# Mamba scan phase: dt·B·u products moved to double-buffered PSUM, with single PSUM banks for the B and C broadcasts and for the y accumulator

A Trainium2 kernel in raw Bass, reviewed for correctness before it was run.

## The reference

~~~python
import numpy as np
import jax
import jax.numpy as jnp
def _softmax(x, axis=-1):
    return jax.nn.softmax(x, axis=axis)
def _gelu(x):
    return jax.nn.gelu(x, approximate=True)
def _silu(x):
    return jax.nn.silu(x)
def _sigmoid(x):
    return jax.nn.sigmoid(x)
def _layernorm(x, axis=-1, eps=1e-05):
    m = jnp.mean(x, axis=axis, keepdims=True)
    v = jnp.var(x, axis=axis, keepdims=True)
    return (x - m) / jnp.sqrt(v + eps)
def _scatter_add(tgt, idx, src, axis=0):
    return tgt.at[idx].add(src)
def _segment_sum(src, seg, n):
    return jax.ops.segment_sum(src, seg, n)
kernel_name = 'mk_macaron_d1_jaxref_r8_437aff'
def setup_inputs(seed: int=0):
    np.random.seed(seed)
    _w = jnp.asarray
    def _L0_attn_setup():
        import jax, jax.numpy as jnp
        import numpy as np
        B, S, H = (1, 256, 128)
        INTER, K, DST, DTR = (256, 4, 16, 64)
        def _ssm(dA, dBu, C):
            xs = (jnp.moveaxis(dA, 1, 0), jnp.moveaxis(dBu, 1, 0), jnp.moveaxis(C, 1, 0))
            state0 = jnp.zeros(dA.shape[:1] + dA.shape[2:], dA.dtype)
            def step(state, inp):
                Ai, dBui, Ci = inp
                state = Ai * state + dBui
                y = jnp.einsum('bhd,bd->bh', state, Ci)
                return (state, y)
            _, ys = jax.lax.scan(step, state0, xs)
            return jnp.moveaxis(ys, 0, 1)
        key = jax.random.key(seed)
        ks = jax.random.split(key, 10)
        sc = 0.02
        return {'x': jax.random.normal(ks[0], (B, S, H), jnp.float32), 'W_in': jax.random.normal(ks[1], (H, 2 * INTER), jnp.float32) * sc, 'conv_w': jax.random.normal(ks[2], (K, 1, INTER), jnp.float32) * sc, 'conv_b': jax.random.normal(ks[3], (INTER,), jnp.float32) * sc, 'W_x': jax.random.normal(ks[4], (INTER, DTR + 2 * DST), jnp.float32) * sc, 'W_dt': jax.random.normal(ks[5], (DTR, INTER), jnp.float32) * sc, 'b_dt': jax.random.normal(ks[6], (INTER,), jnp.float32) * sc, 'A_log': jax.random.normal(ks[7], (INTER, DST), jnp.float32) * sc, 'D': jax.random.normal(ks[8], (INTER,), jnp.float32) * sc, 'W_out': jax.random.normal(ks[9], (INTER, H), jnp.float32) * sc}
    _L0_attn_in = _L0_attn_setup()
    def _L0_ffn_setup():
        import jax, jax.numpy as jnp
        import numpy as np
        D = 128
        H = 512
        E = 64
        K = 3
        B, S = (2, 256)
        C = 64
        key = jax.random.key(seed)
        ks = jax.random.split(key, 6)
        s = 0.02
        return {'x': jax.random.normal(ks[0], (B, S, D), jnp.float32), 'gate_w': jax.random.normal(ks[1], (D, E), jnp.float32) * s, 'gate_b': jnp.zeros((E,), jnp.float32), 'w1': jax.random.normal(ks[2], (E, D, H), jnp.float32) * s, 'b1': jnp.zeros((E, H), jnp.float32), 'w2': jax.random.normal(ks[3], (E, H, D), jnp.float32) * s, 'b2': jnp.zeros((E, D), jnp.float32)}
    _L0_ffn_in = _L0_ffn_setup()
    _d = {'L0_attn_x': _L0_attn_in['x'], 'L0_attn_W_in': _L0_attn_in['W_in'], 'L0_attn_conv_w': _L0_attn_in['conv_w'], 'L0_attn_conv_b': _L0_attn_in['conv_b'], 'L0_attn_W_x': _L0_attn_in['W_x'], 'L0_attn_W_dt': _L0_attn_in['W_dt'], 'L0_attn_b_dt': _L0_attn_in['b_dt'], 'L0_attn_A_log': _L0_attn_in['A_log'], 'L0_attn_D': _L0_attn_in['D'], 'L0_attn_W_out': _L0_attn_in['W_out'], 'L0_ffn_gate_w': _L0_ffn_in['gate_w'], 'L0_ffn_gate_b': _L0_ffn_in['gate_b'], 'L0_ffn_w1': _L0_ffn_in['w1'], 'L0_ffn_b1': _L0_ffn_in['b1'], 'L0_ffn_w2': _L0_ffn_in['w2'], 'L0_ffn_b2': _L0_ffn_in['b2']}
    _x0 = _d['L0_attn_x']
    _d['L0_attn_x'] = jax.random.normal(jax.random.fold_in(jax.random.key(seed), 1), (16, 256, 128), dtype=_x0.dtype)
    del _x0
    return _d
def reference(L0_attn_x, L0_attn_W_in, L0_attn_conv_w, L0_attn_conv_b, L0_attn_W_x, L0_attn_W_dt, L0_attn_b_dt, L0_attn_A_log, L0_attn_D, L0_attn_W_out, L0_ffn_gate_w, L0_ffn_gate_b, L0_ffn_w1, L0_ffn_b1, L0_ffn_w2, L0_ffn_b2):
    def _L0_attn_ref(x, W_in, conv_w, conv_b, W_x, W_dt, b_dt, A_log, D, W_out):
        import jax, jax.numpy as jnp
        import numpy as np
        B, S, H = (1, 256, 128)
        INTER, K, DST, DTR = (256, 4, 16, 64)
        def _ssm(dA, dBu, C):
            xs = (jnp.moveaxis(dA, 1, 0), jnp.moveaxis(dBu, 1, 0), jnp.moveaxis(C, 1, 0))
            state0 = jnp.zeros(dA.shape[:1] + dA.shape[2:], dA.dtype)
            def step(state, inp):
                Ai, dBui, Ci = inp
                state = Ai * state + dBui
                y = jnp.einsum('bhd,bd->bh', state, Ci)
                return (state, y)
            _, ys = jax.lax.scan(step, state0, xs)
            return jnp.moveaxis(ys, 0, 1)
        proj = x @ W_in
        raw, gate = jnp.split(proj, 2, axis=-1)
        conv = jax.lax.conv_general_dilated(raw, conv_w, window_strides=(1,), padding=[(K - 1, 0)], dimension_numbers=('NWC', 'WIO', 'NWC'), feature_group_count=INTER)
        h = jax.nn.silu(conv + conv_b)
        ssm_p = h @ W_x
        ts, Bmat, C = jnp.split(ssm_p, [DTR, DTR + DST], axis=-1)
        dt = jax.nn.softplus(ts @ W_dt + b_dt)
        A = -jnp.exp(A_log)
        dA = jnp.exp(dt[..., None] * A)
        dBu = dt[..., None] * Bmat[:, :, None, :] * h[..., None]
        y = _ssm(dA, dBu, C)
        y = y + h * D
        y = y * jax.nn.silu(gate)
        return y @ W_out
    def _L0_ffn_ref(x, gate_w, gate_b, w1, b1, w2, b2):
        import jax, jax.numpy as jnp
        import numpy as np
        D = 128
        H = 512
        E = 64
        K = 3
        B, S = (2, 256)
        C = 64
        xf = x.reshape(-1, D)
        T = xf.shape[0]
        logits = xf @ gate_w + gate_b
        top_l, top_i = jax.lax.top_k(logits, K)
        gates = jax.nn.softmax(top_l, axis=-1)
        fe = top_i.reshape(-1)
        fg = gates.reshape(-1)
        tok = jnp.repeat(jnp.arange(T), K)
        oh = jax.nn.one_hot(fe, E, dtype=jnp.int32)
        pos = (jnp.cumsum(oh, axis=0) * oh).sum(-1) - 1
        valid = pos < C
        buf = jnp.zeros((E, C, D), x.dtype).at[fe, pos].set(xf[tok], mode='drop')
        h = jax.nn.gelu(jnp.einsum('ecd,edh->ech', buf, w1) + b1[:, None, :], approximate=False)
        y = jnp.einsum('ech,ehd->ecd', h, w2) + b2[:, None, :]
        rows = y[fe, jnp.minimum(pos, C - 1)] * (fg * valid.astype(x.dtype))[:, None]
        out = jnp.zeros_like(xf).at[tok].add(rows)
        return out.reshape(x.shape)
    x = L0_attn_x
    x = x + 0.5 * _L0_ffn_ref(_layernorm(x, axis=-1), L0_ffn_gate_w, L0_ffn_gate_b, L0_ffn_w1, L0_ffn_b1, L0_ffn_w2, L0_ffn_b2)
    x = x + _L0_attn_ref(_layernorm(x, axis=-1), L0_attn_W_in, L0_attn_conv_w, L0_attn_conv_b, L0_attn_W_x, L0_attn_W_dt, L0_attn_b_dt, L0_attn_A_log, L0_attn_D, L0_attn_W_out)
    x = x + 0.5 * _L0_ffn_ref(_layernorm(x, axis=-1), L0_ffn_gate_w, L0_ffn_gate_b, L0_ffn_w1, L0_ffn_b1, L0_ffn_w2, L0_ffn_b2)
    return x
_drawn_inputs = setup_inputs
def setup_inputs(seed=0):
    import zlib
    import numpy as np
    out = dict(_drawn_inputs(seed))
    spreads = {'L0_ffn_gate_b': (0.0, 0.1), 'L0_ffn_b1': (0.0, 0.8), 'L0_ffn_b2': (0.0, 0.1)}
    factors = {'L0_attn_W_in': 8.0,
     'L0_attn_conv_w': 8.0,
     'L0_attn_conv_b': 8.0,
     'L0_attn_W_x': 8.0,
     'L0_attn_b_dt': 8.0,
     'L0_attn_A_log': 8.0,
     'L0_attn_D': 8.0,
     'L0_attn_W_out': 8.0,
     'L0_ffn_w1': 3.287,
     'L0_ffn_w2': 2.974}
    for name, (base, spread) in spreads.items():
        noise = np.random.default_rng([zlib.crc32(name.encode()), seed]).standard_normal(out[name].shape)
        drawn = base * np.exp(spread * noise) if base else spread * noise
        out[name] = jnp.asarray(drawn.astype(out[name].dtype))
    for name, factor in factors.items():
        out[name] = (out[name] * factor).astype(out[name].dtype)
    return out
~~~

## The kernel before

This version passed the check below.

Parts that the change does not touch are left out, as marked.

~~~python
import concourse.bass as bass
from concourse import mybir
from contextlib import ExitStack
FP = mybir.dt.float32
BF = mybir.dt.bfloat16
I32 = mybir.dt.int32
U32 = mybir.dt.uint32
ALU = mybir.AluOpType
ACT = mybir.ActivationFunctionType
P = 128
T = 4096
D = 128
NI = T // P
E = 64
CAP = 64
H = 512
HC = H // P
K = 3
PAIRS = E // 2
RING = 8
ROUNDS = PAIRS // RING
BS, SEQ = 16, 256
C2 = 2
NS = 16
DTR = 64
KC = 4
CH = 512
NQ = T // CH
EPS = 1e-5
PIECES = [(0, 4), (4, 8), (8, 16), (16, 24), (24, 32)]
OUT_PIECES = [(0, 8), (8, 16), (16, 24), (24, 28), (28, 32)]
PIECE = [next(q for q, (i0, i1) in enumerate(PIECES) if i0 <= 4 * g < i1) for g in range(8)]
class Sems:
    def __init__(self, ctx, nc, prefix):
        self._c, self._nc, self._p, self._d = ctx, nc, prefix, {}
    def again(self, use, totals):
        return Use(self, use, totals)
    def __call__(self, name):
        if name not in self._d:
            self._d[name] = self._c.enter_context(self._nc.semaphore(f"{self._p}_{name}"))
# ... lines 41 to 48 left out
LN_TOTALS = dict(stats=NI, meanvar=NI, rstd=13, normed=24, normed_act=8, transposed=8, xT=8)
MOE_TOTALS = dict(logits=4, m8=NI, ix8=NI, ixf=1, mdiff=1, gexp=1, gs=3, V=K, marks=2, mask=2, before=1, offset=1,
# ... lines 51 to 53 left out
def macaron(nc, x_in, W_in, conv_w, conv_b, W_x, W_dt, b_dt, A_log, D_w, W_out,
            gate_w, gate_b, w1, b1, w2, b2, out):
    ctx = ExitStack()
    with ctx:
        def sb(name, shape, dt=FP):
            return ctx.enter_context(nc.sbuf_tensor(name, shape, dt))
        xn_dram = [nc.dram_tensor(f"xn_dram{f}", [T, D], FP).ap() for f in range(2)]
        y_dram = [nc.dram_tensor(f"y_dram{f}", [K * T, D], FP).ap() for f in range(2)]
        b2_dram = nc.dram_tensor("b2_dram", [3, E, D], BF).ap()
        X = sb("X", [P, NI, D])
        R1 = sb("R1", [P, 4096])
        R2 = sb("R2", [P, 4096])
        BIG = sb("BIG", [P, 32768])
# ... lines 67 to 110 left out
        XN = R1[:, :].rearrange("p (i d) -> p i d", d=D)
        XT = R2[:, :]
# ... lines 113 to 117 left out
        V = R2[:, 0:3072].bitcast(BF).rearrange("p (k e i) -> p k e i", k=K, i=NI)
# ... lines 119 to 121 left out
        W = BIG[:, B0 + 2048:B0 + 8192].bitcast(BF)\
# ... lines 123 to 125 left out
        hs = [BIG[:, B1 + 512 * u:B1 + 512 * u + 512] for u in range(2)]
        hb = [BIG[:, B1 + 1024 + 512 * u:B1 + 1536 + 512 * u] for u in range(2)]
        hT = [BIG[:, B1 + 2048 + 512 * u:B1 + 2560 + 512 * u].rearrange("p (c n) -> p c n", c=HC)
              for u in range(2)]
        xt = [BIG[:, B1 + 3072 + 128 * u:B1 + 3200 + 128 * u] for u in range(2)]
        yo = [BIG[:, B1 + 3328 + 128 * s:B1 + 3456 + 128 * s] for s in range(RING)]
        b2s = [BIG[0:3, B1 + 4352 + 128 * s:B1 + 4480 + 128 * s].bitcast(BF).rearrange("w (a d) -> w a d", a=2)
               for s in range(RING)]
        B2 = B1 + 4352 + 128 * RING
        iotaE = BIG[:, B2:B2 + 1024].bitcast(BF).rearrange("p (e i) -> p e i", i=NI)
        place = [BIG[:, c:c + 1024].bitcast(BF).rearrange("p (n i) -> p n i", i=NI)
                 for c in (B0, B0 + 1024, B1 + 3072)]
        assert B2 + 1024 <= 32768
        xg = [R1[:, 128 * s:128 * s + 128] for s in range(RING)]
        gdiag = [R2[:, :], BIG[:, B0:B0 + 4096], BIG[:, B0 + 4096:B0 + 8192]]
        YK = BIG[:, 0:K * 4096].rearrange("p (k i d) -> p k i d", k=K, d=D)
        DT, DTU, HH, SG = [BIG[:, 8192 * m:8192 * m + 8192].rearrange("p (h t) -> p h t", h=C2)
                           for m in range(4)]
        cv = BIG[:, 4200:4200 + 2 * C2 * CH].rearrange("p (u h t) -> p u h t", u=2, h=C2)
        ts = R1[0:DTR, 0:2 * CH].rearrange("p (u t) -> p u t", u=2)
        bcr = R1[32:64, 1024:2048].rearrange("p (u t) -> p u t", u=2)
        dA = R1[:, 0:2048].rearrange("p (u h b t) -> p u h b t", u=2, h=C2, b=2)
        prod = R2[:, 0:2048].rearrange("p (u h t) -> p u h t", u=2, h=C2)
        Cs = R2[:, 2048:3072].rearrange("p (u t) -> p u t", u=2)
        AHEAD = 4
        CRED = 2
        ps = ctx.enter_context(nc.psum_tensor("ps", [P, 8, 512], FP))
        L = ps[:, 0:4, :].rearrange("p g (k e) -> p (g k) e", e=E)
        state = [R1[:, 2048:3072], R1[:, 3072:4096], state_more[:, 0, :], state_more[:, 1, :]]
        G = Sems(ctx, nc, "g")
        M = Sems(ctx, nc, "m")
        moe_sems, ln_sems = Sems(ctx, nc, "e"), Sems(ctx, nc, "l")
        F = [moe_sems.again(n, MOE_TOTALS) for n in range(2)]
        LNS = [ln_sems.again(n, LN_TOTALS) for n in range(3)]
        w1v = w1.rearrange("(a j) d h -> j d a h", a=2)
        b2v = b2_dram.rearrange("w (a j) d -> j w a d", a=2)
        w2v = w2.rearrange("(a j) (p c) d -> j p a (c d)", a=2, c=HC)
        def ln_vector(e, S, before_stats=None):
            for g in range(9):
                for i in range(4 * g, 4 * g + 4) if g < 8 else ():
                    if before_stats:
                        before_stats(i)
                    nc.vector.bn_stats(st[:, i, :], X[:, i, :]).then_inc(S("stats"), 1)
                for i in range(4 * g - 4, 4 * g) if g else ():
                    e.wait_ge(*S.at("stats", i + 1))
                    nc.vector.bn_aggr(mv[:, i, :], st[:, i, :]).then_inc(S("meanvar"), 1)
            n = 0
            def step(instruction):
                nonlocal n
                n += 1
# ... lines 176 to 190 left out
            for i in range(NI):
                if i % 4 < 3:
                    nc.vector.tensor_scalar(XN[:, i, :], X[:, i, :], mv[:, i, 0:1], rstd[:, i:i + 1],
                                            ALU.subtract, ALU.mult).then_inc(S("normed"), 1)
        def ln_scalar(e, S):
            e.wait_ge(*S.at("rstd", LN_TOTALS["rstd"]))
# ... lines 197 to 207 left out
        def ln_copy(e, S, g, in_time_order):
# ... lines 209 to 212 left out
            else:
                dst = XT.rearrange("d (i p) -> d i p", i=NI)[:, 4 * g:4 * g + 4, :]
            nc.scalar.activation(dst, src, ACT.Copy).then_inc(S("xT"), 1)
        EARLY = (2, 3)
        def weights(name, f, r, s):
# ... lines 218 to 222 left out
        def moe_sync(e, S, f):
# ... lines 224 to 227 left out
            def load_w2(r, s):
                b, loaded, _ = weights("w2", f, r, s)
                e.dma_start(wbuf[b][:, 1024:2048].rearrange("p (a h) -> p a h", a=2),
                            w2v[bass.ds(RING * r + s, 1)].rearrange("o p a h -> (o p) a h")).then_inc(loaded, 16)
            def load_b2(r, s):
                e.dma_start(b2s[s], b2v[bass.ds(RING * r + s, 1)].rearrange("o w a d -> (o w) a d")).then_inc(G(f"b2_{s}"), 16)
            def reload_w1(j, s, r):
                if not (type(r) is int and r == ROUNDS - 1 and s in EARLY):
# ... lines 236 to 256 left out
            if f == 0:
                for k in range(K):
                    e.dma_start(y_dram[0][k * T:(k + 1) * T, :].rearrange("(p a i) d -> p a (i d)", p=P, a=8),
                                zeros[:, :].unsqueeze(1).broadcast_to([P, 8, 512])).then_inc(S("zeroed"), 16)
            for s in range(2):
                reload_w1(RING + s, s, 1)
# ... lines 263 to 270 left out
        def moe_scalar(e, S, LS, f):
# ... lines 272 to 276 left out
            for k in range(K):
                e.wait_ge(*S.at("V", k + 1))
                nc.scalar.activation(W[:, k, 0], V[:, k], ACT.Copy, scale=high[:, 0:1]).then_inc(S("WH"), 1)
            e.wait_ge(*S.at("mdiff", 1))
            nc.scalar.activation(gate[:, :, :], gate[:, :, :], ACT.Exp).then_inc(S("gexp"), 1)
            def xt_copy(j, s, r):
                e.wait_ge(*S.at("x_psum", j + 1))
                if not (type(j) is int and j < 2):
                    e.wait_ge(*S.at("h_psum", j - 1))
                nc.scalar.activation(xt[s % 2], ps[:, 7 * (s % 2), 0:P], ACT.Copy).then_inc(S("xt"), 1)
            def gelu(j, s, r):
                e.wait_ge(*S.at("hb", j + 1))
# ... lines 289 to 292 left out
            def gate_diagonals(j, s, r):
                if s % 4 == 3:
                    return
                for k in range(K):
                    nc.scalar.activation(gdiag[k][:, bass.ds(P * j, P)], ident[:, :], ACT.Copy,
                                         scale=gate[:, bass.ds(j, 1), k]).then_inc(S("gdiag"), 1)
            nc.scalar.activation(gtmp[:, :], ident[:, 0:1], ACT.Gelu)
            for j in range(3):
# ... lines 301 to 316 left out
        def moe_tensor(e, S, LS, f):
# ... lines 318 to 339 left out
            for i in range(NI):
                nc.tensor.matmul(ps[:, 4, 0:E], earlier[:, :], marks[:, :, i], start=(i == 0), stop=False)
            nc.tensor.matmul(ps[:, 4, 0:E], diag_m[:, :], ones[:, :], start=False, stop=True).then_inc(S("before"), 1)
            e.wait_ge(*S.at("WL", 1))
            for k in range(K):
# ... lines 345 to 361 left out
            def t_in(j, s, r):
                e.wait_ge(G(f"gathered{s}"), 16 * (ROUNDS * f + r + 1))
                if later(j):
                    e.wait_ge(*S.at("xt", j - 1))
                nc.tensor.transpose(ps[:, 7 * (s % 2), 0:P], xg[s], ident[:, :]).then_inc(S("x_psum"), 1)
            def mm1(j, s, r):
                e.wait_ge(*S.at("xt", j + 1))
# ... lines 369 to 417 left out
        def moe_vector(e, S, LS, f, before_stats=None):
# ... lines 419 to 441 left out
            nc.vector.tensor_tensor(W[:, 0, 1], V[:, 0], low[:, 0, :].unsqueeze(1).broadcast_to([P, E, NI]),
                                    ALU.mult).then_inc(S("WL"), 1)
            e.wait_ge(*S.at("before", 1))
            nc.vector.scalar_tensor_tensor(out=marks[:, :, 0], in0=ps[:, 4, 0:E], scalar=float(2 * CAP),
                                           in1=marks[:, :, 0], op0=ALU.min, op1=ALU.add).then_inc(S("offset"), 1)
            e.wait_ge(*S.at("offset", 1))
            e.wait_ge(*S.at("mask", 2))
# ... lines 449 to 455 left out
            for n in range(6):
                e.wait_ge(*S.at("picked", n + 1))
                nc.vector.tensor_tensor(picked[:, :, 0:half], picked[:, :, 0:half], picked[:, :, half:2 * half],
                                        ALU.add).then_inc(S("picked"), 1)
                half //= 2
            e.wait_ge(*S.at("picked", 7))
# ... lines 462 to 469 left out
            nc.vector.scalar_tensor_tensor(out=gate[:, :, :], in0=gate[:, :, :], scalar=0.5,
                                           in1=gsum[:, :].unsqueeze(2).broadcast_to([P, NI, K]),
                                           op0=ALU.mult, op1=ALU.mult).then_inc(S("gs"), 1)
            n = 0
            def dec(instruction):
# ... lines 475 to 484 left out
            nc.vector.tensor_single_scalar(si[:, :], ci[:, :], NI - 1, ALU.bitwise_and).then_inc(S("decode"), 1)
            nc.vector.tensor_scalar(base, high_part, float(NI), float(-NI), ALU.mult, ALU.add).then_inc(S("decode"), 1)
            e.wait_ge(*S.at("decode", 3))
            nc.vector.tensor_tensor(tok, base, si[:, :], ALU.add).then_inc(S("decode"), 1)
            nc.vector.tensor_tensor(k32, low_part, si[:, :], ALU.subtract).then_inc(S("decode"), 1)
            e.wait_ge(*S.at("decode", 4))
# ... lines 491 to 494 left out
            nc.vector.scalar_tensor_tensor(out=row, in0=k32, scalar=float(T // NI), in1=tok,
                                           op0=ALU.mult, op1=ALU.add).then_inc(S("decode"), 1)
            e.wait_ge(*S.at("decode", 8))
            nc.vector.tensor_tensor(row_idx[:, :], row, empty, ALU.add).then_inc(S("decode"), 1)
            def later(j):
                return not (type(j) is int and j < 2)
# ... lines 501 to 505 left out
            def bias1(j, s, r):
# ... lines 507 to 510 left out
                nc.vector.tensor_tensor(hb[s % 2].rearrange("p (c n) -> p c n", n=CAP),
                                        ps[:, 3 + s % 2, :].rearrange("p (c n) -> p c n", n=CAP), bias,
                                        ALU.add).then_inc(S("hb"), 1)
            def y_copy(j, s, r):
                e.wait_ge(*S.at("y_psum", j + 1))
# ... lines 516 to 522 left out
        def moe_residual(e, S, f, g):
            i = 4 * g + 3
            e.wait_ge(G(f"yk{PIECE[g]}"), 16 * K * (f + 1))
            for k in range(K):
                if k:
                    e.wait_ge(*S.at("x4", K * g + k))
                nc.vector.scalar_tensor_tensor(out=X[:, i, :], in0=YK[:, k, i, :], scalar=gate[:, i, k:k + 1],
                                               in1=X[:, i, :], op0=ALU.mult, op1=ALU.add).then_inc(S("x4"), 1)
                if k == 0:
                    e.wait_ge(*S.at("sum", g + 1))
                    t = X[:, 4 * g:4 * g + 3, :].rearrange("p i d -> p (i d)")
                    nc.vector.tensor_tensor(t, t, ps[:, g, 0:3 * D], ALU.add).then_inc(S("x"), 1)
        def moe_residual_ahead(e, S, i):
            if i % 4 == 0:
# ... lines 537 to 542 left out
        def moe_pool(e, S, LS, f):
# ... lines 544 to 550 left out
            for k in range(1, K):
                e.wait_ge(*S.at("V", k + 1))
                nc.gpsimd.tensor_tensor(W[:, k, 1], V[:, k], low[:, k, :].unsqueeze(1).broadcast_to([P, E, NI]),
                                        ALU.mult).then_inc(S("WL_pool"), 1)
            e.wait_ge(*S.at("xn_stored", 16))
            e.wait_ge(*S.at("decode", 6))
            def gather(j):
# ... lines 558 to 560 left out
                nc.gpsimd.indirect_dma_start(
                    xg[s], None, xn_dram[f], bass.IndirectOffsetOnAxis(tok_idx[:, j:j + 1].bitcast(U32), 0),
                    bounds_check=T - 1, oob_is_err=False).then_inc(G(f"gathered{s}"), 16)
            for j in range(RING):
                gather(j)
# ... lines 566 to 570 left out
            for j in range(PAIRS):
                s = j % RING
                e.wait_ge(*S.at("yo", j + 1))
                nc.gpsimd.indirect_dma_start(
                    y_dram[f], bass.IndirectOffsetOnAxis(row_idx[:, j:j + 1].bitcast(U32), 0), yo[s], None,
                    bounds_check=K * T - 1, oob_is_err=False).then_inc(G(f"scattered{s}"), 16)
                if j + RING < PAIRS:
                    gather(j + RING)
        def mamba_tensor(e):
            LS = LNS[1]
# ... lines 581 to 602 left out
                    last = nc.tensor.matmul(ps[0:DTR + 2 * NS, u, :], Wx[:, h, :], HH[:, h, bass.ds(CH * q, CH)],
                                            start=(h == 0), stop=(h == C2 - 1))
                last.then_inc(M("x_psum"), 1)
            def dt_proj(q, u, r):
                e.wait_ge(M("ts"), q + 1 + CRED)
                e.wait_ge(M("z"), q - 2 + CRED + 1)
                for h in range(C2):
                    last = nc.tensor.matmul(ps[:, 2 + 2 * u + h, :], Wdt[:, h * P:(h + 1) * P], ts[:, u, :],
                                            start=True, stop=True)
                last.then_inc(M("dt_psum"), 1)
            e.wait_ge(M("conv"), 2 * (NQ - 1 + CRED))
            x_proj(0, 0, 0)
            x_proj(1, 1, 0)
            e.wait_ge(M("conv"), 2 * (NQ + CRED))
            e.wait_ge(M("sg"), NQ + CRED)
            pipeline(e, 2, NQ // 2, [(0, dt_proj), (2, x_proj)])
            e.wait_ge(M("z"), NQ + CRED)
            e.wait_ge(M("stack"), NQ + CRED)
            e.wait_ge(M("diagD"), C2)
            def spread_b(q, n):
                step = NS * q + n
                e.wait_ge(M("dbu"), step - 2 + CRED + 1)
                nc.tensor.matmul(ps[:, 2 * (n % 2), :], sel[0:96, n:n + 1].broadcast_to([96, P]), stack[0:96, bass.ds(CH * q, CH)],
                                 start=True, stop=True).then_inc(M("b_psum"), 1)
            def spread_c(q, n):
                step = NS * q + n
                e.wait_ge(M("cs"), step - 2 + CRED + 1)
                nc.tensor.matmul(ps[:, 1 + 2 * (n % 2), :], sel[0:96, NS + n:NS + n + 1].broadcast_to([96, P]), stack[0:96, bass.ds(CH * q, CH)],
                                 start=True, stop=True).then_inc(M("c_psum"), 1)
            def chunk(q, u, last_chunk):
                for n in range(NS):
                    for ahead, spread in ((3, spread_c), (4, spread_b)):
                        if n + ahead < NS:
                            spread(q, n + ahead)
                        elif not last_chunk:
                            spread(q + 1, n + ahead - NS)
                    if n == 0:
                        e.wait_ge(M("y"), q - 2 + CRED + 1)
                        for h in range(C2):
                            nc.tensor.matmul(ps[:, 4 + 2 * u + h, :], diagD[:, h, :], HH[:, h, bass.ds(CH * q, CH)],
                                             start=True, stop=False)
                    e.wait_ge(M("prod"), NS * q + n + 1 + AHEAD)
                    for h in range(C2):
                        last = nc.tensor.matmul(ps[:, 4 + 2 * u + h, :], ident[:, :], prod[:, n % 2, h, :],
                                                start=False, stop=(n == NS - 1))
                    last.then_inc(M("summed"), 1)
            for n in range(4):
                spread_b(0, n)
                if n < 3:
                    spread_c(0, n)
            with e.Fori(0, NQ // 2 - 1) as r:
                for u in range(2):
                    chunk(2 * r + u, u, False)
            for u in range(2):
                chunk(NQ - 2 + u, u, u == 1)
            e.wait_ge(M("y"), NQ + CRED)
            for g in range(8):
                if g >= 2:
                    e.wait_ge(M("x"), g - 1)
                for k in range(4):
                    for h in range(C2):
                        lhsT = SG[:, h, :].rearrange("p (q i) -> p i q", i=NI)[:, 4 * g + k, :]
                        last = nc.tensor.matmul(ps[:, g % 2, k * P:(k + 1) * P], lhsT, Wout[:, h, :],
                                                start=(h == 0), stop=(h == C2 - 1))
                last.then_inc(M("o_psum"), 1)
        def mamba_scalar(e):
            LS = LNS[1]
            def own_wait():
                e.sem_inc(M("held"), 1)
            ln_scalar(e, LS)
            for g in range(8):
                ln_copy(e, LS, g, True)
            def last_tap(q, u, r):
                e.wait_ge(M("raw_psum"), q + 1)
                e.wait_ge(M("h"), q - 2 + CRED + 1)
                for h in range(C2):
# ... lines 679 to 686 left out
            def h_silu(q, u, r):
                e.wait_ge(M("conv"), 2 * (q + 1 + CRED))
                own_wait()
                nc.scalar.activation(HH[:, :, bass.ds(CH * q, CH)], cv[:, u, :, :], ACT.Silu).then_inc(M("h"), 1)
            last_tap(0, 0, 0)
            pipeline(e, 2, NQ // 2, [(-1, h_silu), (1, last_tap), (0, gate_silu)])
            h_silu(NQ - 1, 1, NQ // 2 - 1)
            def x_parts(q, u, r):
                e.wait_ge(M("x_psum"), q + 1)
                e.wait_ge(M("dt_psum"), q - 2 + CRED + 1)
                nc.scalar.activation(ts[:, u, :], ps[0:DTR, u, :], ACT.Copy).then_inc(M("ts"), 1)
                nc.scalar.activation(stack[0:32, bass.ds(CH * q, CH)], ps[DTR:DTR + 2 * NS, u, :], ACT.Copy)\
                    .then_inc(M("hi"), 1)
            def mid(q, u, r):
                e.wait_ge(M("rest"), q + 1 + CRED)
                own_wait()
                nc.scalar.activation(stack[32:64, bass.ds(CH * q, CH)], bcr[:, u, :], ACT.Copy).then_inc(M("mid"), 1)
            def exponential(q, u, r):
                e.wait_ge(M("minus_abs"), q + 1)
# ... lines 706 to 711 left out
            pipeline(e, 2, NQ // 2, [(2, x_parts), (0, exponential), (1, mid)])
            e.wait_ge(M("exp"), NQ)
            for q in range(NQ):
                t = DTU[:, :, CH * q:CH * q + CH]
                nc.scalar.activation(t, t, ACT.Ln, bias=1.0).then_inc(M("ln"), 1)
            e.wait_ge(M("stack"), NQ + CRED)
            e.wait_ge(M("dA_zero"), 1)
            with e.Fori(0, NQ) as q:
                for n in range(NS):
                    step = NS * q + n
                    if n == 0:
                        e.wait_ge(M("dt"), q + 1)
                    e.wait_ge(M("scanned"), step - 2 + AHEAD + 1)
                    own_wait()
                    for h in range(C2):
                        nc.scalar.activation(
                            dA[:, n % 2, h, :, 1:SEQ],
                            DT[:, h, bass.ds(CH * q, CH)].rearrange("p (b t) -> p b t", b=2)[:, :, 1:SEQ],
                            ACT.Exp, scale=An[:, h, n:n + 1]).then_inc(M("dA"), 1)
                    e.wait_ge(M("c_psum"), step + 1)
                    e.wait_ge(M("prod"), step - 2 + AHEAD + 1)
                    nc.scalar.activation(Cs[:, n % 2, :], ps[:, 1 + 2 * (n % 2), :], ACT.Copy).then_inc(M("cs"), 1)
        def mamba_vector(e):
            ln_vector(e, LNS[1], lambda i: moe_residual_ahead(e, F[0], i))
            def conv(q, u, r):
                e.wait_ge(M("last_tap"), q + 1)
                for k in range(KC - 1):
                    back = KC - 1 - k
                    for h in range(C2):
                        o = cv[:, u, h, :].rearrange("p (b t) -> p b t", b=2)[:, :, back:]
                        row = ps[:, 2 * u + h, :].rearrange("p (b t) -> p b t", b=2)[:, :, 0:SEQ - back]
                        if k:
                            e.wait_ge(M("tap"), 2 * C2 * q + C2 * (k - 1) + h + 1)
                        nc.vector.scalar_tensor_tensor(out=o, in0=row, scalar=vcol[:, h, k:k + 1], in1=o,
                                                       op0=ALU.mult, op1=ALU.add)\
                            .then_inc(M("tap" if k < KC - 2 else "conv"), 1)
            pipeline(e, 2, NQ // 2, [(0, conv)])
            def rest(q, u, r):
                e.wait_ge(M("hi"), q + 1)
                e.wait_ge(M("stack"), q - 2 + CRED + 1)
                nc.vector.tensor_tensor(bcr[:, u, :], ps[DTR:DTR + 2 * NS, u, :], stack[0:32, bass.ds(CH * q, CH)],
                                        ALU.subtract).then_inc(M("rest"), 1)
            def z(q, u, r):
# ... lines 755 to 757 left out
                                                   vcol[:, h, 5:6], None, ALU.add)
                last.then_inc(M("z"), 1)
            def minus_abs(q, u, r):
                e.wait_ge(M("z"), q + 1 + CRED)
                t = DT[:, :, bass.ds(CH * q, CH)]
                nc.vector.scalar_tensor_tensor(out=DTU[:, :, bass.ds(CH * q, CH)], in0=t, scalar=-1.0, in1=t,
                                               op0=ALU.mult, op1=ALU.min).then_inc(M("minus_abs"), 1)
            e.wait_ge(M("h"), NQ + CRED)
            rest(0, 0, 0)
            z(0, 0, 0)
            rest(1, 1, 0)
            pipeline(e, 2, NQ // 2, [(0, minus_abs), (2, rest), (1, z)])
            def dt(q):
                e.wait_ge(M("ln"), q + 1)
                t = DT[:, :, bass.ds(CH * q, CH)]
                nc.vector.scalar_tensor_tensor(out=t, in0=t, scalar=0.0, in1=DTU[:, :, bass.ds(CH * q, CH)],
                                               op0=ALU.max, op1=ALU.add).then_inc(M("dt"), 1)
            def dtu(q):
                e.wait_ge(M("dt"), q + 1)
                nc.vector.tensor_tensor(DTU[:, :, bass.ds(CH * q, CH)], DT[:, :, bass.ds(CH * q, CH)],
                                        HH[:, :, bass.ds(CH * q, CH)], ALU.mult).then_inc(M("dtu"), 1)
            def y_out(q, u):
                e.wait_ge(M("summed"), NS * q + NS + CRED)
                t = SG[:, :, bass.ds(CH * q, CH)]
                nc.vector.tensor_tensor(t, ps[:, 4 + 2 * u:6 + 2 * u, :], t, ALU.mult).then_inc(M("y"), 1)
            def times_b(q, n):
                step = NS * q + n
                if n == 0:
                    e.wait_ge(M("dtu"), q + 1)
                e.wait_ge(M("b_psum"), step + 1)
                e.wait_ge(M("prod"), step - AHEAD + AHEAD + 1)
                nc.vector.tensor_tensor(state[n % AHEAD].rearrange("p (h t) -> p h t", h=C2),
                                        DTU[:, :, bass.ds(CH * q, CH)],
                                        ps[:, 2 * (n % 2), :].unsqueeze(1).broadcast_to([P, C2, CH]),
                                        ALU.mult).then_inc(M("dbu"), 1)
            def scan(q, n):
                step = NS * q + n
                e.wait_ge(M("dbu"), step + CRED + 1)
                e.wait_ge(M("dA"), 2 * step + 2)
                nc.vector.tensor_tensor_scan(state[n % AHEAD], dA[:, n % 2].rearrange("p h b t -> p (h b t)"),
                                             state[n % AHEAD], 0.0, ALU.mult, ALU.add).then_inc(M("scanned"), 1)
            def chunk(q, u, first, last, first_two=False):
                for n in range(NS):
                    if n < NS - 1:
                        times_b(q, n + 1)
                    elif not last:
                        times_b(q + 1, 0)
                    scan(q, n)
                    if n == 3 and not first:
                        y_out(q - 1, 1 - u)
                    if n == 9 and not first_two and not last:
                        dtu(q + 1)
            for q in range(NQ):
                dt(q)
                if q == NQ - 3:
                    times_b(0, 0)
            for u in range(2):
                chunk(u, u, u == 0, False, True)
            with e.Fori(1, NQ // 2 - 1) as r:
                for u in range(2):
                    chunk(2 * r + u, u, False, False)
            for u in range(2):
                chunk(NQ - 2 + u, u, False, u == 1)
            y_out(NQ - 1, 1)
        def mamba_residual(e, i):
            def add(g):
                e.wait_ge(M("o_psum"), g + 1)
                t = X[:, 4 * g:4 * g + 4, :].rearrange("p i d -> p (i d)")
                nc.vector.tensor_tensor(t, t, ps[:, g % 2, :], ALU.add).then_inc(M("x"), 1)
            if i % 4 == 0:
                if i == 0:
                    add(0)
                if i + 4 < NI:
                    add(i // 4 + 1)
                e.wait_ge(M("x"), i // 4 + 1)
        def mamba_pool(e):
            def lo(q, u, r):
                e.wait_ge(M("mid"), q + 1)
                nc.gpsimd.tensor_tensor(stack[64:96, bass.ds(CH * q, CH)], bcr[:, u, :],
                                        stack[32:64, bass.ds(CH * q, CH)], ALU.subtract).then_inc(M("stack"), 1)
            lo(0, 0, 0)
            pipeline(e, 2, NQ // 2, [(1, lo)])
            e.wait_ge(M("stack"), NQ + CRED)
            e.wait_ge(M("dt_psum"), NQ + CRED)
            nc.gpsimd.memset(dA[:, :, :, :, 0:1], 0.0).then_inc(M("dA_zero"), 1)
            e.wait_ge(M("dA_zero"), 1)
            for q in range(3):
                e.wait_ge(M("dt"), q + 1)
                nc.gpsimd.tensor_tensor(DTU[:, :, CH * q:CH * q + CH], DT[:, :, CH * q:CH * q + CH],
                                        HH[:, :, CH * q:CH * q + CH], ALU.mult).then_inc(M("dtu"), 1)
            with e.Fori(0, NQ) as q:
                for n in range(NS):
                    step = NS * q + n
                    e.wait_ge(M("scanned"), step + AHEAD + 1)
                    e.wait_ge(M("cs"), step + CRED + 1)
                    e.wait_ge(M("summed"), step - 2 + CRED + 1)
                    nc.gpsimd.tensor_tensor(prod[:, n % 2], state[n % AHEAD].rearrange("p (h t) -> p h t", h=C2),
                                            Cs[:, n % 2, :].unsqueeze(1).broadcast_to([P, C2, CH]),
                                            ALU.mult).then_inc(M("prod"), 1)
        block = ctx.enter_context(nc.Block())
        @block.sync
        def _(e):
# ... lines 860 to 877 left out
            for k in range(K):
                e.dma_start(y_dram[1][k * T:(k + 1) * T, :].rearrange("(p a i) d -> p a (i d)", p=P, a=8),
                            zeros[:, :].unsqueeze(1).broadcast_to([P, 8, 512])).then_inc(M("zeroed"), 16)
            e.wait_ge(M("o_psum"), 8)
            moe_sync(e, F[1], 1)
# ... lines 883 to 889 left out
        def _(e):
            def expert_numbers():
                nc.gpsimd.iota(iotaE, pattern=[[1, E], [0, NI]], base=0, channel_multiplier=0,
                               allow_small_or_imprecise_dtypes=True).then_inc(G("code"), 1)
            nc.gpsimd.memset(vrow[:, :], 0.0).then_inc(G("vrow0"), 1)
            nc.gpsimd.memset(ident[:, :], 0.0).then_inc(G("id0"), 1)
            nc.gpsimd.memset(zeros[:, :], 0.0).then_inc(G("zeros"), 1)
            e.wait_ge(G("id0"), 1)
            nc.gpsimd.affine_select(out=ident[:, :], in_=ident[:, :], compare_op=ALU.not_equal, fill=1.0, base=0,
                                    pattern=[[-1, P]], channel_multiplier=1).then_inc(G("ident"), 1)
            expert_numbers()
            nc.gpsimd.iota(low[:, :, :], pattern=[[32, K], [1, NI]], base=0, channel_multiplier=0,
                           allow_small_or_imprecise_dtypes=True).then_inc(G("code"), 1)
            nc.gpsimd.iota(high[:, :], pattern=[[0, 1]], base=1, channel_multiplier=1,
                           allow_small_or_imprecise_dtypes=True).then_inc(G("code"), 1)
            nc.gpsimd.memset(earlier[:, :], 1.0).then_inc(G("ones"), 1)
            nc.gpsimd.memset(diag_m[:, :], -1.0).then_inc(G("ones"), 1)
# ... lines 907 to 912 left out
            nc.gpsimd.affine_select(out=diag_m[:, :], in_=diag_m[:, :], compare_op=ALU.is_equal, fill=0.0, base=0,
                                    pattern=[[-1, P]], channel_multiplier=1).then_inc(G("code"), 1)
            nc.gpsimd.memset(sel[:, :], 0.0).then_inc(G("sel0"), 1)
            for name in ("sg", "h", "ts", "rest", "z", "dt_psum", "stack", "summed", "dbu",
                         "cs", "y"):
# ... lines 918 to 922 left out
            for g in range(3):
                e.wait_ge(G("sel"), g)
                part = sel[32 * g:32 * g + 32, :]
                nc.gpsimd.affine_select(out=part, in_=part, compare_op=ALU.not_equal, fill=1.0, base=0,
                                        pattern=[[-1, 2 * NS]], channel_multiplier=1)\
                    .then_inc(G("sel"), 1)
            e.wait_ge(G("sel"), 3)
            e.wait_ge(G("b2"), 16)
            nc.gpsimd.tensor_copy(b2_parts[:, 0, :], b2_rows).then_inc(G("b2_split"), 1)
# ... lines 932 to 948 left out
        def _(e):
# ... lines 950 to 955 left out
            for h in range(C2):
                e.wait_ge(G("vT"), h + 1)
                nc.scalar.activation(vcol[:, h, :], ps[:, 2 + h, 0:8], ACT.Copy).then_inc(G("vcol"), 1)
            nc.scalar.activation(An[:, :, :], An[:, :, :], ACT.Exp).then_inc(G("A"), 1)
            e.wait_ge(G("A"), 1)
            nc.scalar.activation(An[:, :, :], An[:, :, :], ACT.Copy, scale=-1.0).then_inc(G("A"), 1)
            for h in range(C2):
                e.wait_ge(G("vcol"), h + 1)
                nc.scalar.activation(diagD[:, h, :], ident[:, :], ACT.Copy, scale=vcol[:, h, 6:7])\
                    .then_inc(M("diagD"), 1)
            moe_scalar(e, F[0], LNS[0], 0)
            e.wait_ge(G("A"), 2)
# ... lines 968 to 977 left out
        def _(e):
            e.wait_ge(G("ident"), 1)
            e.wait_ge(G("rows"), 16)
            for c in range(HC):
                nc.tensor.transpose(ps[:, 4 + c, 0:E], rows.rearrange("e (p c) -> e c p", c=HC)[:, c, :],
                                    ident[0:E, 0:E]).then_inc(G("biasT"), 1)
            e.wait_ge(G("mw"), 16 * 9)
            for h in range(C2):
# ... lines 986 to 991 left out
            moe_tensor(e, F[0], LNS[0], 0)
            e.wait_ge(G("sel"), 3)
            mamba_tensor(e)
            moe_tensor(e, F[1], LNS[2], 1)
_INS = ['L0_attn_x', 'L0_attn_W_in', 'L0_attn_conv_w', 'L0_attn_conv_b', 'L0_attn_W_x', 'L0_attn_W_dt',
        'L0_attn_b_dt', 'L0_attn_A_log', 'L0_attn_D', 'L0_attn_W_out', 'L0_ffn_gate_w', 'L0_ffn_gate_b',
        'L0_ffn_w1', 'L0_ffn_b1', 'L0_ffn_w2', 'L0_ffn_b2']
_OUTS = [((BS, SEQ, D), 'float32')]
def kernel(**inputs):
# ... lines 1001 to 1005 left out
    for name in _INS:
        a = _np.ascontiguousarray(inputs[name])
        arrays[f"in_{name}"] = a
        args.append(nc.dram_tensor(f"in_{name}", a.shape, mybir.dt.from_np(a.dtype), kind="ExternalInput").ap())
    for i, (shape, dtype) in enumerate(_OUTS):
        dt = mybir.dt.from_np(_np.dtype(dtype))
        args.append(nc.dram_tensor(f"out_{i}", shape, dt, kind="ExternalOutput").ap())
# ... lines 1013 to 1016 left out
~~~

## The change

The selective-scan phase now writes the dt·B·u product into two PSUM pairs, `dBu = [ps[:, 2:4, :], ps[:, 4:6, :]]`. The scan reads its second operand from there and writes the SBUF `state` ring, so it no longer runs in place. The banks are paid for by giving the B broadcast bank 0, the C broadcast bank 1 and the y accumulator banks 6 and 7, with credit waits one step tighter. TensorE issues its broadcasts in a new order around `skip(q)`, and the wait on `prod` moves from `times_b` to `scan`. The loops on TensorE and VectorE now take one chunk per trip.

~~~diff
--- before.py
+++ after.py
@@ -143,14 +143,15 @@
                            for m in range(4)]
         cv = BIG[:, 4200:4200 + 2 * C2 * CH].rearrange("p (u h t) -> p u h t", u=2, h=C2)
         ts = R1[0:DTR, 0:2 * CH].rearrange("p (u t) -> p u t", u=2)
         bcr = R1[32:64, 1024:2048].rearrange("p (u t) -> p u t", u=2)
+        ps = ctx.enter_context(nc.psum_tensor("ps", [P, 8, 512], FP))
         dA = R1[:, 0:2048].rearrange("p (u h b t) -> p u h b t", u=2, h=C2, b=2)
+        dBu = [ps[:, 2:4, :], ps[:, 4:6, :]]
         prod = R2[:, 0:2048].rearrange("p (u h t) -> p u h t", u=2, h=C2)
         Cs = R2[:, 2048:3072].rearrange("p (u t) -> p u t", u=2)
         AHEAD = 4
         CRED = 2
-        ps = ctx.enter_context(nc.psum_tensor("ps", [P, 8, 512], FP))
         L = ps[:, 0:4, :].rearrange("p g (k e) -> p (g k) e", e=E)
         state = [R1[:, 2048:3072], R1[:, 3072:4096], state_more[:, 0, :], state_more[:, 1, :]]
         G = Sems(ctx, nc, "g")
         M = Sems(ctx, nc, "m")
@@ -620,42 +621,47 @@
             e.wait_ge(M("stack"), NQ + CRED)
             e.wait_ge(M("diagD"), C2)
             def spread_b(q, n):
                 step = NS * q + n
-                e.wait_ge(M("dbu"), step - 2 + CRED + 1)
-                nc.tensor.matmul(ps[:, 2 * (n % 2), :], sel[0:96, n:n + 1].broadcast_to([96, P]), stack[0:96, bass.ds(CH * q, CH)],
+                e.wait_ge(M("dbu"), step - 1 + CRED + 1)
+                nc.tensor.matmul(ps[:, 0, :], sel[0:96, n:n + 1].broadcast_to([96, P]), stack[0:96, bass.ds(CH * q, CH)],
                                  start=True, stop=True).then_inc(M("b_psum"), 1)
             def spread_c(q, n):
                 step = NS * q + n
-                e.wait_ge(M("cs"), step - 2 + CRED + 1)
-                nc.tensor.matmul(ps[:, 1 + 2 * (n % 2), :], sel[0:96, NS + n:NS + n + 1].broadcast_to([96, P]), stack[0:96, bass.ds(CH * q, CH)],
+                e.wait_ge(M("cs"), step - 1 + CRED + 1)
+                nc.tensor.matmul(ps[:, 1, :], sel[0:96, NS + n:NS + n + 1].broadcast_to([96, P]), stack[0:96, bass.ds(CH * q, CH)],
                                  start=True, stop=True).then_inc(M("c_psum"), 1)
-            def chunk(q, u, last_chunk):
+            def skip(q):
+                e.wait_ge(M("y"), q - 1 + CRED + 1)
+                for h in range(C2):
+                    nc.tensor.matmul(ps[:, 6 + h, :], diagD[:, h, :], HH[:, h, bass.ds(CH * q, CH)],
+                                     start=True, stop=False)
+            def ahead(spread, q, n, last_chunk):
+                if n < NS:
+                    spread(q, n)
+                elif not last_chunk:
+                    spread(q + 1, n - NS)
+            def chunk(q, last_chunk):
                 for n in range(NS):
-                    for ahead, spread in ((3, spread_c), (4, spread_b)):
-                        if n + ahead < NS:
-                            spread(q, n + ahead)
-                        elif not last_chunk:
-                            spread(q + 1, n + ahead - NS)
+                    ahead(spread_c, q, n + 2, last_chunk)
+                    if n != 1:
+                        ahead(spread_b, q, n + 3, last_chunk)
                     if n == 0:
-                        e.wait_ge(M("y"), q - 2 + CRED + 1)
-                        for h in range(C2):
-                            nc.tensor.matmul(ps[:, 4 + 2 * u + h, :], diagD[:, h, :], HH[:, h, bass.ds(CH * q, CH)],
-                                             start=True, stop=False)
+                        skip(q)
+                        spread_b(q, 4)
                     e.wait_ge(M("prod"), NS * q + n + 1 + AHEAD)
                     for h in range(C2):
-                        last = nc.tensor.matmul(ps[:, 4 + 2 * u + h, :], ident[:, :], prod[:, n % 2, h, :],
+                        last = nc.tensor.matmul(ps[:, 6 + h, :], ident[:, :], prod[:, n % 2, h, :],
                                                 start=False, stop=(n == NS - 1))
                     last.then_inc(M("summed"), 1)
-            for n in range(4):
-                spread_b(0, n)
-                if n < 3:
-                    spread_c(0, n)
-            with e.Fori(0, NQ // 2 - 1) as r:
-                for u in range(2):
-                    chunk(2 * r + u, u, False)
-            for u in range(2):
-                chunk(NQ - 2 + u, u, u == 1)
+            spread_b(0, 0)
+            spread_c(0, 0)
+            spread_b(0, 1)
+            spread_c(0, 1)
+            spread_b(0, 2)
+            with e.Fori(0, NQ - 1) as q:
+                chunk(q, False)
+            chunk(NQ - 1, True)
             e.wait_ge(M("y"), NQ + CRED)
             for g in range(8):
                 if g >= 2:
                     e.wait_ge(M("x"), g - 1)
@@ -729,9 +735,9 @@
                             DT[:, h, bass.ds(CH * q, CH)].rearrange("p (b t) -> p b t", b=2)[:, :, 1:SEQ],
                             ACT.Exp, scale=An[:, h, n:n + 1]).then_inc(M("dA"), 1)
                     e.wait_ge(M("c_psum"), step + 1)
                     e.wait_ge(M("prod"), step - 2 + AHEAD + 1)
-                    nc.scalar.activation(Cs[:, n % 2, :], ps[:, 1 + 2 * (n % 2), :], ACT.Copy).then_inc(M("cs"), 1)
+                    nc.scalar.activation(Cs[:, n % 2, :], ps[:, 1, :], ACT.Copy).then_inc(M("cs"), 1)
         def mamba_vector(e):
             ln_vector(e, LNS[1], lambda i: moe_residual_ahead(e, F[0], i))
             def conv(q, u, r):
                 e.wait_ge(M("last_tap"), q + 1)
@@ -775,51 +781,49 @@
             def dtu(q):
                 e.wait_ge(M("dt"), q + 1)
                 nc.vector.tensor_tensor(DTU[:, :, bass.ds(CH * q, CH)], DT[:, :, bass.ds(CH * q, CH)],
                                         HH[:, :, bass.ds(CH * q, CH)], ALU.mult).then_inc(M("dtu"), 1)
-            def y_out(q, u):
+            def y_out(q):
                 e.wait_ge(M("summed"), NS * q + NS + CRED)
                 t = SG[:, :, bass.ds(CH * q, CH)]
-                nc.vector.tensor_tensor(t, ps[:, 4 + 2 * u:6 + 2 * u, :], t, ALU.mult).then_inc(M("y"), 1)
+                nc.vector.tensor_tensor(t, ps[:, 6:8, :], t, ALU.mult).then_inc(M("y"), 1)
             def times_b(q, n):
                 step = NS * q + n
                 if n == 0:
                     e.wait_ge(M("dtu"), q + 1)
                 e.wait_ge(M("b_psum"), step + 1)
-                e.wait_ge(M("prod"), step - AHEAD + AHEAD + 1)
-                nc.vector.tensor_tensor(state[n % AHEAD].rearrange("p (h t) -> p h t", h=C2),
-                                        DTU[:, :, bass.ds(CH * q, CH)],
-                                        ps[:, 2 * (n % 2), :].unsqueeze(1).broadcast_to([P, C2, CH]),
+                nc.vector.tensor_tensor(dBu[n % 2], DTU[:, :, bass.ds(CH * q, CH)],
+                                        ps[:, 0, :].unsqueeze(1).broadcast_to([P, C2, CH]),
                                         ALU.mult).then_inc(M("dbu"), 1)
             def scan(q, n):
                 step = NS * q + n
                 e.wait_ge(M("dbu"), step + CRED + 1)
                 e.wait_ge(M("dA"), 2 * step + 2)
+                e.wait_ge(M("prod"), step - AHEAD + AHEAD + 1)
                 nc.vector.tensor_tensor_scan(state[n % AHEAD], dA[:, n % 2].rearrange("p h b t -> p (h b t)"),
-                                             state[n % AHEAD], 0.0, ALU.mult, ALU.add).then_inc(M("scanned"), 1)
-            def chunk(q, u, first, last, first_two=False):
+                                             dBu[n % 2].rearrange("p h t -> p (h t)"), 0.0, ALU.mult, ALU.add)\
+                    .then_inc(M("scanned"), 1)
+            def chunk(q, first, last, first_two=False):
                 for n in range(NS):
                     if n < NS - 1:
                         times_b(q, n + 1)
                     elif not last:
                         times_b(q + 1, 0)
                     scan(q, n)
-                    if n == 3 and not first:
-                        y_out(q - 1, 1 - u)
+                    if n == 1 and not first:
+                        y_out(q - 1)
                     if n == 9 and not first_two and not last:
                         dtu(q + 1)
             for q in range(NQ):
                 dt(q)
                 if q == NQ - 3:
                     times_b(0, 0)
-            for u in range(2):
-                chunk(u, u, u == 0, False, True)
-            with e.Fori(1, NQ // 2 - 1) as r:
-                for u in range(2):
-                    chunk(2 * r + u, u, False, False)
-            for u in range(2):
-                chunk(NQ - 2 + u, u, False, u == 1)
-            y_out(NQ - 1, 1)
+            for q in range(2):
+                chunk(q, q == 0, False, True)
+            with e.Fori(2, NQ - 1) as q:
+                chunk(q, False, False)
+            chunk(NQ - 1, False, True)
+            y_out(NQ - 1)
         def mamba_residual(e, i):
             def add(g):
                 e.wait_ge(M("o_psum"), g + 1)
                 t = X[:, 4 * g:4 * g + 4, :].rearrange("p i d -> p (i d)")
~~~

## The check

The check is the build for the chip, then a run in the instruction-level simulator with its race detector on. The run must end, and the outputs must be finite and agree with the reference within bounds. The ways it can end:

A. it passes
B. a data race: two accesses to the same memory (SBUF, PSUM or DRAM) that nothing orders, a PSUM bank conflict among them
C. a semaphore race: a wait that different increments can meet, or an increment or clear that is not ordered with a wait and can change what the wait sees
D. deadlock or hang: instructions wait on each other for ever, whether the build finds the cycle, the simulator stops, or the run times out
E. NaN or inf turns up in an output or on the way
F. wrong values: finite, but they differ from the reference by more than the check allows
G. a read of memory that was never written or still holds another tile's data, or an access out of bounds
H. the build refuses the kernel: no space, an operand or instruction that the hardware rules do not allow, or a check of the builder such as low-precision accumulation
I. the chip stops the program with an error

## The review, before the run

The credits of `prod` and `scanned` lie in left-out lines and are taken as AHEAD = 4; the other credits of the scan phase are CRED = 2.

**Least trusted: reuse of `dBu`.** VectorE runs `times_b(n+1)`, `scan(n)`, `times_b(n+2)`. The last writes `dBu[n % 2]` directly after `scan(n)` read it.
- No wait separates the two. `b_psum` for n+2 does not depend on `scan(n)`.
- The hazard is write-after-read on one in-order engine. The Trainium skill's VectorE page says the next op does not start until the pipe has drained, and its stale-data measurements concern read-after-write.
- The read-after-write here is guarded by `e.wait_ge(M("dbu"), step + CRED + 1)`. That wait also orders the two writes of one pair.
- Only a detector that wants a semaphore for same-engine write-after-read would object.

**Bank 0.** `spread_b(step)` waits for `dbu` ≥ step + 2, so `times_b(step-1)` has finished reading. `times_b` waits for `b_psum` ≥ step + 1. Safe.

**Bank 1.** `spread_c(step)` waits for `cs` ≥ step + 2, so copy step-1 is done. ScalarE waits for `c_psum`. Safe.

**Banks 6 and 7.** `skip(q)` waits for `y` ≥ q + 2, so `y_out(q-1)` is done. `y_out(q)` waits for all 16(q+1) sums. Each h has its own bank, so a `start=True` clears nothing else. Safe.

**Entry to the phase.** Banks 2–5 held `dt_proj` results. `minus_abs` makes VectorE wait for every `z` before its first `times_b`. TensorE waits for `sg`, `z` and `stack` before it reuses banks 0, 1, 6 and 7.

**Exit.** TensorE waits for `y` ≥ NQ + CRED. The final `y_out` follows the last scan, and through `summed` and `prod` the last C copy.

**`state` ring.** `scan` waits for `prod` ≥ step + 1, so with four credits product step-4 is done before its slot is overwritten. `times_b` no longer touches `state`, so moving the wait is right.

**Broadcast order.** The prelude issues b0, c0, b1, c1, b2. Trip n = 0 issues c2, b3, `skip`, b4; n = 1 issues c3 only; n = 2 issues c4, b5. Trips 13–15 issue the next chunk's b0–b2, and trips 14–15 its c0–c1. No step is missed or repeated, and the last chunk issues none beyond 15.

**Deadlock.**
- At n = 0, `skip(q)` needs `y_out(q-1)`, which follows `scan(q,1)`. That scan needs b0–b2 and c0, which are already issued; b3 needs only `times_b(2)`.
- b4 needs `times_b(3)`, which needs b3 and `y_out(q-1)`, but not product 0 of this chunk.
- In general b(n+3) needs `scan(n)`, which needs product n-4 and `dA(n)`.
- c(n+2) needs copy n+1, which needs product n-1; TensorE already waited for that one.
- Pool's product n needs sum n-2. No cycle.

**Loops.** TensorE takes q = 0..6 and then 7. VectorE takes 0, 1, then 2..6, then 7. `dtu` covers 0–2 on Pool and 3–7 from chunks 2–6. `y_out` runs for 0–6 inside chunks and 7 at the end. Since 16 is a multiple of 4, `n % 2` and `n % 4` hold across chunks.

**Operands.** `times_b` has one PSUM input (bank 0) and an fp32 PSUM output. `scan` has one PSUM input, and `y_out` has one. This respects the PSUM page's limit of one PSUM tensor input for VectorE. Both scan inputs are 1024 contiguous elements. `times_b` writes across two banks; `y_out` already read across two.

**Numerics.** The products and the recurrence are unchanged in fp32. Column 0 of `dA` is still zeroed and ordered by `dA_zero`. VectorE fills all of `dBu` before any scan reads it.

Chances: A 0.72, B 0.15, C 0.02, D 0.03, E 0.01, F 0.02, G 0.01, H 0.03, I 0.01.

Forecast: A.

## The result

The version failed with a data race.

~~~text
RaceCondition: Single-core race (core 0)
WRITE(ps) without proper synchronization with prior op READ(ps) which is DVE instruction #518, but this WRITE is only synchronized with DVE instructions through #517.
Prior Instruction I-3740 : DVE TensorScalarPtr wait:S[m_prod]>=1 out=[dt.float32@R1_set+2048:[[4096, 128], [1, 1024]]] in=[dt.float32@R1_set:[[4096, 128], [1, 1024]], 0, dt.float32@ps_set+1024:[[4096, 128], [1, 1024]]] op0=AluOpType.mult reverse0=False op1=AluOpType.add reverse1=False apply_transpose=False is_tensor_scalar_addr=False is_scalar_tensor_tensor=True is_tensor_tensor_scan=True negate_second_output=False  update:S[m_scanned]++1
Current Instruction I-3742 : DVE TensorTensor wait:S[m_b_psum]>=3 out=[dt.float32@ps_set+1024:[[4096, 128], [1, 1024]]] in=[dt.float32@BIG_set+8192:[[32768, 128], [4096, 2], [1, 512]], dt.float32@ps_set:[[4096, 128], [0, 2], [1, 512]]] op=AluOpType.mult  update:S[m_dbu]++1
~~~

## The repair

A later version passed the same check. Against the failing version:

~~~diff
--- before.py
+++ after.py
@@ -785,18 +785,19 @@
             def y_out(q):
                 e.wait_ge(M("summed"), NS * q + NS + CRED)
                 t = SG[:, :, bass.ds(CH * q, CH)]
                 nc.vector.tensor_tensor(t, ps[:, 6:8, :], t, ALU.mult).then_inc(M("y"), 1)
             def times_b(q, n):
                 step = NS * q + n
                 if n == 0:
                     e.wait_ge(M("dtu"), q + 1)
                 e.wait_ge(M("b_psum"), step + 1)
+                e.wait_ge(M("scanned"), step - 2 + AHEAD + 1)
                 nc.vector.tensor_tensor(dBu[n % 2], DTU[:, :, bass.ds(CH * q, CH)],
                                         ps[:, 0, :].unsqueeze(1).broadcast_to([P, C2, CH]),
                                         ALU.mult).then_inc(M("dbu"), 1)
             def scan(q, n):
                 step = NS * q + n
                 e.wait_ge(M("dbu"), step + CRED + 1)
                 e.wait_ge(M("dA"), 2 * step + 2)
                 e.wait_ge(M("prod"), step - AHEAD + AHEAD + 1)
                 nc.vector.tensor_tensor_scan(state[n % AHEAD], dA[:, n % 2].rearrange("p h b t -> p (h b t)"),
~~~

## Why

**The fault.** `dBu` has two PSUM pairs, so `times_b(step)` overwrites the pair that `scan(step-2)` read. VectorE issues them in the order `times_b(n+1)`, `scan(n)`, `times_b(n+2)`, so the overwrite comes directly after the read, or with a `y_out` or `dtu` between them. After the change `times_b` keeps one wait, `e.wait_ge(M("b_psum"), step + 1)`, plus the `dtu` wait when n is 0. Neither depends on `scan(step-2)`.

**Reading the message.**
- The current instruction waits for `S[m_b_psum]>=3`. That is `step + 1` with step 2, so it is `times_b(0, 2)`. It writes `ps_set+1024`, which is bank 2, the start of `dBu[0]`.
- The prior instruction is a scan waiting for `S[m_prod]>=1`. Its wait is `step - AHEAD + AHEAD + 1`, so it is `scan(0, 0)`. It reads `ps_set+1024` and writes `R1_set+2048`, which is `state[0]`.

This is the first reuse of a `dBu` pair.

**Why the order stops one instruction short.** `b_psum` reaches 3 through `spread_b(0, 2)`, which waits for `dbu` ≥ 2 - 1 + 2 + 1 = 4. With two credits that means `times_b(0, 0)` and `times_b(0, 1)` are complete. `times_b(0, 1)` is the VectorE compute instruction just before `scan(0, 0)`. That fits "only synchronized with DVE instructions through #517" when the read is #518, although the message does not identify #517.

Every later step has the same gap. `spread_b(step)` proves `times_b(step-1)`, which stands before `scan(step-2)` in VectorE's code. TensorE's earlier waits on `prod` do not reach far enough either: when it issues `spread_b(n+3)` in trip n, they cover product n-1, hence `scan(n-1)`, where `scan(n+1)` is needed.

**What the change took away.** Before, `times_b` wrote `state[n % AHEAD]` and waited for `prod` ≥ step + 1. That proved product step-4, and Pool makes that product only after `scanned` shows `scan(step-4)`, the slot's previous reader on VectorE. The wait on Pool's product therefore also ordered the same-engine reuse. The change moved it to `scan`, where it still protects `state`. The new buffer got no wait of its own for the reuse.

**The repair.** One line is added in `times_b`: `e.wait_ge(M("scanned"), step - 2 + AHEAD + 1)`. With the four credits that the `AHEAD` term implies, step 2 waits for 5, which is exactly `scan(0, 0)` complete. Steps 0 and 1 wait for 3 and 4, which the credits already meet. The awaited scan always stands earlier in VectorE's own code, so the wait makes no cycle.

This is a true completion order between the read and the overwrite, so it removes the fault and does not merely silence the check. The repair diff contains nothing else, and that version passed. Banks 0, 1, 6 and 7, the broadcast order, `skip`, the per-chunk loops and the moved `prod` wait therefore did not have to be changed back.

**Not settled.** The lines that grant the `scanned` and `prod` credits are left out. No run shows what the added wait costs in time. No run shows whether the overlap would actually corrupt a value.

## On a chip

Nothing shown settles it. The Trainium skill's VectorE page says an instruction that is not held may start before the pipe has emptied, and by its quadrant rule `times_b` would not be held here, since all operands start at partition 0 and the scan has no pointer scalar; its stale-data measurements, however, are of read-after-write only. If the overlap did reach the scan's reads, the scan would silently take a later step's product.

## The review in hindsight

The review put the right place first and stated the missing order exactly: "No wait separates the two. `b_psum` for n+2 does not depend on `scan(n)`." It named the cause but gave B only 0.15 and forecast A.

The step that went wrong is "the next op does not start until the pipe has drained". It let a hardware timing habit stand in for an order, although the check runs a race detector, and the review itself had named the kind that would object. The page it relied on adds that the drain is not a data-visibility fence and that an op which is not held starts earlier.

Another step was right but could have shown what `dBu` lacked: "`times_b` no longer touches `state`, so moving the wait is right." The passing version keeps that move, and left in `times_b` the wait would prove no scan later than `scan(step-4)`. Following the old `prod` wait through Pool's wait on `scanned` would have shown that it also ordered `times_b` behind the slot's previous scan. No line gave `dBu` the like.

## What to carry to other kernels

When a buffer moves to a new ring, list the waits that guarded the old one and find, for the new one, which semaphore proves the last read on each reading engine before each overwrite, even when reader and writer share an engine. In the run above, program order on VectorE did not satisfy the race detector for a write after a read. Follow the chain to the exact instruction: here it proved the VectorE compute instruction just before the scan and stopped there. A wait that is moved because its named buffer moved may also have carried a second order.
